# A change to a kernel

A Trainium2 kernel in Tile for eight cores. Each change is traced through the code before it is run; then its result is given, and at the end why.

## The inputs

From the reference program:

~~~python
kernel_name = 'mk_flamingo_gated_d1_seqx_r4_2a2c68'
~~~

The reference program's inputs, by name, type and shape, before any split over the cores:

~~~text
x: bfloat16 [4, 1024, 256]
ctx_1024: bfloat16 [4, 77, 256]
g_xattn: bfloat16 [1]
g_ffn: bfloat16 [1]
L0_xattn_W_q: bfloat16 [256, 256]
L0_xattn_b_q: bfloat16 [256]
L0_xattn_W_k: bfloat16 [256, 256]
L0_xattn_b_k: bfloat16 [256]
L0_xattn_W_v: bfloat16 [256, 256]
L0_xattn_b_v: bfloat16 [256]
L0_xattn_W_o: bfloat16 [256, 256]
L0_xattn_b_o: bfloat16 [256]
L0_ffn_ln_g: bfloat16 [256]
L0_ffn_ln_b: bfloat16 [256]
L0_ffn_Wr: bfloat16 [256, 7]
L0_ffn_W1: bfloat16 [7, 256, 1024]
L0_ffn_W3: bfloat16 [7, 256, 1024]
L0_ffn_W2: bfloat16 [7, 1024, 256]
L0_ffn_W1s: bfloat16 [256, 1024]
L0_ffn_W3s: bfloat16 [256, 1024]
L0_ffn_W2s: bfloat16 [1024, 256]
~~~

## The kernel

This version passes the check below.

~~~python
from concourse import mybir
from concourse.replica_groups import get_cc_xor_peer_info
import concourse.bass as bass
F32 = mybir.dt.float32
F16 = mybir.dt.float16
BF = mybir.dt.bfloat16
FR = mybir.dt.float32r
U32 = mybir.dt.uint32
AF = mybir.ActivationFunctionType
ALU = mybir.AluOpType
AX = mybir.AxisListType
B, S, D, T = 4, 1024, 256, 77
TP = 78
H, E, FF = 16, 7, 1024
CAPACITY = 732
EARLY = 6
EPS = 1e-5
GROUP = [list(range(8))]
NF = 2 * B * E
ET = mybir.EngineType
MANUAL = {ET.PE, ET.DVE, ET.Activation}
def input_shard_spec():
    return {}
def kernel(tc, ins, outs):
    nc = tc.nc
    out = outs[0]
    V, A, P, PE, SP = nc.vector, nc.scalar, nc.gpsimd, nc.tensor, nc.sync
    pid = nc.partition_id()
    with tc.sbuf_pool(name="const", bufs=1) as cp, tc.sbuf_pool(name="wts", bufs=1) as wp, tc.psum_pool(
        name="ps", bufs=1
    ) as ps:
        def bank(tag, dt=F32):
            return ps.tile([128, 512 if dt == F32 else 1024], dt, tag=tag, name="ps" + tag, bufs=2)
        def xbank(dt=F32):
            return bank("X", dt)
        ap_ctx = tc.sbuf_pool(name="attn", bufs=1)
        ap = ap_ctx.__enter__()
        order = tc.manual_schedule(engines=MANUAL | {ET.SP, ET.Pool})
        order.__enter__()
        xt = cp.tile([128, B, D], BF, name="xt")
        xv = ins["x"][:].rearrange("b (p c) d -> p b c d", c=8)
        ctx_sb = ap.tile([T, B, D], BF, name="ctx_sb")
        w_sb = {}
        for n in ("W_k", "W_q", "W_v", "W_o"):
            w_sb[n] = ap.tile([128, 2, D], BF, name=n)
        def load_w(n):
            SP.dma_start(out=w_sb[n][:], in_=ins["L0_xattn_" + n][:].rearrange("(k p) i -> p k i", p=128))
        brow = ap.tile([1, 2, H, 32], BF, name="brow")
        V.memset(brow[:, :, :, 16:32], 0.0)
        V.memset(brow[:, 0, :, 16:17], -4.0)
        rows = ap.tile([1, 4, D], BF, name="rows")
        gs = ap.tile([1, 2], BF, name="gs")
        idb = cp.tile([128, 128], BF, name="idb")
        P.memset(idb[:], 0.0)
        P.affine_select(out=idb[:], in_=idb[:], pattern=[[-1, 128]], base=0, channel_multiplier=1,
                        compare_op=ALU.not_equal, fill=1.0)
        SP.dma_start(out=ctx_sb[:], in_=ins["ctx_1024"][:].rearrange("b t d -> t b d"))
        load_w("W_k")
        A.dma_start(out=brow[:, 0, :, 0:16], in_=ins["L0_xattn_b_k"][:].rearrange("(o h d) -> o h d", o=1, d=16))
        A.dma_start(out=brow[:, 1, :, 0:16], in_=ins["L0_xattn_b_q"][:].rearrange("(o h d) -> o h d", o=1, d=16))
        for b in (0, 2):
            SP.dma_start(out=xt[:, b : b + 2].unsqueeze(2), in_=xv[:, b : b + 2, bass.ds(pid, 1), :])
        load_w("W_q")
        load_w("W_v")
        load_w("W_o")
        P.dma_start(out=rows[:, 2, :], in_=ins["L0_ffn_ln_g"][:].unsqueeze(0))
        P.dma_start(out=rows[:, 3, :], in_=ins["L0_ffn_ln_b"][:].unsqueeze(0))
        P.dma_start(out=rows[:, 0, :], in_=ins["L0_xattn_b_v"][:].unsqueeze(0))
        P.dma_start(out=gs[:, 0:1], in_=ins["g_xattn"][:].unsqueeze(0))
        P.dma_start(out=gs[:, 1:2], in_=ins["g_ffn"][:].unsqueeze(0))
        P.dma_start(out=rows[:, 1, :], in_=ins["L0_xattn_b_o"][:].unsqueeze(0))
        A.preload_act_table_set("exp_and_others")
        wr_sb = ap.tile([128, 2, E], BF, name="wr_sb")
        SP.dma_start(out=wr_sb[:], in_=ins["L0_ffn_Wr"].rearrange("(k p) e -> p k e", p=128))
        w1s = wp.tile([128, 2, FF], BF, name="w1s")
        w3s = wp.tile([128, 2, FF], BF, name="w3s")
        w2s = wp.tile([128, 8, D], BF, name="w2s")
        SP.dma_start(out=w1s[:], in_=ins["L0_ffn_W1s"].rearrange("(k p) f -> p k f", p=128))
        SP.dma_start(out=w3s[:], in_=ins["L0_ffn_W3s"].rearrange("(k p) f -> p k f", p=128))
        SP.dma_start(out=w2s[:], in_=ins["L0_ffn_W2s"].rearrange("(k p) d -> p k d", p=128))
        w1, w3, w2 = [], [], []
        def load_expert(e, pool):
            t1 = pool.tile([128, 2, FF], BF, name=f"w1_{e}")
            t3 = pool.tile([128, 2, FF], BF, name=f"w3_{e}")
            t2 = pool.tile([128, 8, D], BF, name=f"w2_{e}")
            SP.dma_start(out=t1[:], in_=ins["L0_ffn_W1"][e].rearrange("(k p) f -> p k f", p=128))
            SP.dma_start(out=t3[:], in_=ins["L0_ffn_W3"][e].rearrange("(k p) f -> p k f", p=128))
            SP.dma_start(out=t2[:], in_=ins["L0_ffn_W2"][e].rearrange("(k p) d -> p k d", p=128))
            w1.append(t1)
            w3.append(t3)
            w2.append(t2)
        for e in range(EARLY):
            load_expert(e, wp)
        mhalf = cp.tile([128, 2], F32, name="mhalf")
        P.memset(mhalf[:], -0.5)
        ones = cp.tile([128, 128], BF, name="ones")
        V.memset(ones[:], 1.0)
        wkT = ap.tile([128, 2, H, 32], BF, name="wkT")
        V.memset(wkT[:, :, :, 16:32], 0.0)
        wqT = ap.tile([128, 2, H, 32], FR, name="wqT")
        V.memset(wqT[:, :, :, 16:32].bitcast(F32), 0.0)
        ctxT = ap.tile([128, 2, B, TP], BF, name="ctxT")
        V.memset(ctxT[:, :, :, T:TP], 0.0)
        mps = [ap.tile([128, H, 32], F16, name=f"mp{i}") for i in range(2)]
        for m in mps:
            V.memset(m[:], 0.0)
        zrow = cp.tile([1, 512], BF, name="zrow")
        V.memset(zrow[:], 0.0)
        idf = cp.tile([128, 128], F32, name="idf")
        idh = cp.tile([128, 128], F16, name="idh")
        V.tensor_copy(idf[:], idb[:])
        V.tensor_copy(idh[:], idb[:])
        every = [cp.tile([128, 8, D], BF, name=f"every{b}") for b in range(B)]
        vh = ap.tile([T, B, H, 17], F16, name="vh")
        P.memset(vh[:, :, :, 16:17], 1.0)
        def transpose_w(n, p):
            for k in range(2):
                for o in range(2):
                    PE.transpose(p[:, k * 256 + o * 128 : k * 256 + o * 128 + 128],
                                 w_sb[n][:, o, k * 128 : k * 128 + 128], idb[:])
        cps = xbank(BF)
        cpv = cps[:, 0 : 2 * B * TP].rearrange("p (k b t) -> p k b t", k=2, b=B)
        for k in range(2):
            for b in range(B):
                PE.transpose(cpv[:, k, b, 0:T], ctx_sb[:, b, k * 128 : k * 128 + 128], idb[0:T, 0:T])
        for k in range(2):
            A.activation(ctxT[:, k, :, 0:T], cpv[:, k, :, 0:T], AF.Copy)
        p = xbank(BF)
        transpose_w("W_k", p)
        A.activation(wkT[:].rearrange("p k h d -> p (k h) d")[:, :, 0:16],
                     p[:, 0:512].rearrange("p (h d) -> p h d", d=16), AF.Copy)
        one = ones[0:1, 0:1]
        cv = cp.tile([128, 16], F32, name="cv")
        cvk = ap.tile([128, 4], F32, name="cvk")
        gz = cp.tile([128, 2], F32, name="gz")
        tg = cp.tile([128, 2], F32, name="tg")
        cvp = bank("Y")
        for i in range(2):
            for c in range(4):
                PE.matmul(cvp[:, 4 * i + c : 4 * i + c + 1], brow[:, i, 4 * c : 4 * c + 4, :].rearrange("o h d -> o (h d)"), one,
                          start=True, stop=True)
        A.activation(cvk[:], cvp[:, 0:4], AF.Copy, scale=0.25)
        A.activation(cv[:, 0:8], cvp[:, 0:8], AF.Copy)
        KA = ap.tile([128, 4, B, TP], FR, name="KA")
        kps = []
        for c in range(4):
            kp = bank("AB"[c % 2])
            for k in range(2):
                PE.matmul(kp[:, 0 : B * TP], wkT[:, k, 4 * c : 4 * c + 4, :].rearrange("p h d -> p (h d)"),
                          ctxT[:, k].rearrange("p b t -> p (b t)"), start=(k == 0), stop=(k == 1))
            kps.append(kp)
            if c < 2:
                A.activation(KA[:, c].rearrange("p b t -> p (b t)"), kp[:, 0 : B * TP], AF.Identity,
                             bias=cvk[:, c : c + 1], scale=0.25)
        p = xbank(BF)
        transpose_w("W_q", p)
        A.activation(wqT[:].rearrange("p k h d -> p (k h) d")[:, :, 0:16],
                     p[:, 0:512].rearrange("p (h d) -> p h d", d=16), AF.Copy)
        wvT = ap.tile([128, 2, D], BF, name="wvT")
        woT = ap.tile([128, 2, D], FR, name="woT")
        p = xbank(BF)
        transpose_w("W_v", p)
        A.activation(wvT[:].rearrange("p k d -> p (k d)"), p[:, 0:512], AF.Copy)
        st = ap.tile([128, B, 6], F32, name="st")
        mv = ap.tile([128, B, 2], F32, name="mv")
        rstd = ap.tile([128, B], F32, name="rstd")
        xn = ap.tile([128, B, D], F32, name="xn")
        xnT = ap.tile([128, 2, 512], FR, name="xnT")
        QA = ap.tile([128, 4, 512], FR, name="QA")
        def stats(hf):
            for b in (2 * hf, 2 * hf + 1):
                V.bn_stats(st[:, b], xt[:, b])
            for b in (2 * hf, 2 * hf + 1):
                V.bn_aggr(mv[:, b], st[:, b])
            bs = slice(2 * hf, 2 * hf + 2)
            V.tensor_scalar(rstd[:, bs], mv[:, bs, 1], EPS, None, op0=ALU.add)
            P.tensor_tensor(rstd[:, bs], rstd[:, bs], mhalf[:], op=ALU.pow)
        def normed(hf):
            for b in (2 * hf, 2 * hf + 1):
                V.tensor_scalar(xn[:, b], xt[:, b], mv[:, b, 0:1], rstd[:, b : b + 1], op0=ALU.subtract, op1=ALU.mult)
        def normedT(hf):
            hs = slice(256 * hf, 256 * hf + 256)
            two = [xbank(), xbank()]
            for b in (2 * hf, 2 * hf + 1):
                for k in range(2):
                    PE.transpose(two[k][:, (b % 2) * 128 : (b % 2) * 128 + 128], xn[:, b, k * 128 : k * 128 + 128], idf[:])
            A.activation(xnT[:, 0, hs], two[0][:, 0:256], AF.Copy)
            V.tensor_copy(xnT[:, 1, hs], two[1][:, 0:256])
        def queries(hf):
            hs = slice(256 * hf, 256 * hf + 256)
            for c2 in range(2):
                qp = xbank() if hf else bank("AB"[c2])
                for c in (2 * c2, 2 * c2 + 1):
                    for k in range(2):
                        PE.matmul(qp[:, (c % 2) * 256 : (c % 2) * 256 + 256],
                                  wqT[:, k, 4 * c : 4 * c + 4, :].rearrange("p h d -> p (h d)"), xnT[:, k, hs],
                                  start=(k == 0), stop=(k == 1))
                for c in (2 * c2, 2 * c2 + 1):
                    src = qp[:, (c % 2) * 256 : (c % 2) * 256 + 256]
                    if c2:
                        V.tensor_scalar(QA[:, c, hs], src, cv[:, 4 + c : 5 + c], None, op0=ALU.add)
                    else:
                        A.activation(QA[:, c, hs], src, AF.Identity, bias=cv[:, 4 + c : 5 + c])
        def columns():
            p = bank("Y")
            for i, r in enumerate((2, 3, 0)):
                for k in range(2):
                    PE.matmul(p[:, 2 * i + k : 2 * i + k + 1], rows[:, r, 128 * k : 128 * k + 128], one, start=True, stop=True)
            PE.matmul(p[:, 6:8], ones[0:1, :], gs[:], start=True, stop=True)
            A.activation(cv[:, 8:16], p[:, 0:8], AF.Copy)
            A.activation(gz[:], p[:, 0:2], AF.Copy, scale=(1.0 + EPS) ** -0.5)
            A.activation(tg[:], cv[:, 14:16], AF.Tanh)
        def values():
            for b2 in range(2):
                vp = bank("Y")
                for b in (2 * b2, 2 * b2 + 1):
                    for k in range(2):
                        PE.matmul(vp[0:T, (b % 2) * 256 : (b % 2) * 256 + 256], ctxT[:, k, b, 0:T], wvT[:, k],
                                  start=(k == 0), stop=(k == 1))
                vv = vp[0:T, :].rearrange("p (b h d) -> p (b h) d", b=2, d=16)
                vhv = vh[:, 2 * b2 : 2 * b2 + 2].rearrange("p b h d -> p (b h) d")[:, :, 0:16]
                A.activation(vhv, vv, AF.Copy)
        bvB = ap.tile([128, 2, 128], FR, name="bvB")
        xb = ap.tile([128, B, D], F32, name="xb")
        bias_sb = ap.tile([128, D], F32, name="bias_sb")
        def prep_wo():
            p = xbank(BF)
            transpose_w("W_o", p)
            A.activation(woT[:].rearrange("p k d -> p (k d)"), p[:, 0:512], AF.Copy)
        def prep_o():
            p = xbank()
            for k in range(2):
                PE.matmul(p[:, 0:D], bvB[:, k], woT[:, k], start=(k == 0), stop=False)
            PE.matmul(p[:, 0:D], ones[0:1, :], rows[:, 1, :], start=False, stop=True)
            A.activation(bias_sb[:], p[:, 0:D], AF.Copy, scale=tg[:, 0:1])
            for b in range(B):
                P.tensor_tensor(xb[:, b], xt[:, b], bias_sb[:], op=ALU.add)
        gwr = ap.tile([128, 2, 8], F32, name="gwr")
        g12 = ap.tile([128, 2, 16], FR, name="g12")
        bB = ap.tile([128, 2, 128], BF, name="bB")
        br8 = ap.tile([128, 8], F32, name="br8")
        iota = cp.tile([128, 128], BF, name="iota")
        iota7 = cp.tile([128, E], F32, name="iota7")
        tri = cp.tile([128, 128], BF, name="tri")
        ramp = cp.tile([128, 16], BF, name="ramp")
        below = cp.tile([128, 8], BF, name="below")
        tb = cp.tile([128, 8, 128], BF, name="tb")
        def prep_pool():
            P.tensor_copy(bvB[:], cv[:, 12:14].unsqueeze(2).to_broadcast([128, 2, 128]))
            P.memset(gwr[:], 0.0)
            P.iota(iota7[:], pattern=[[1, E]], base=0, channel_multiplier=0, allow_small_or_imprecise_dtypes=True)
            for k in range(2):
                P.tensor_scalar(gwr[:, k, 0:E], wr_sb[:, k], gz[:, k : k + 1], None, op0=ALU.mult)
            P.tensor_copy(g12[:, :, 0:8], gwr[:])
            P.tensor_tensor(g12[:, :, 8:16], gwr[:], g12[:, :, 0:8].bitcast(F32), op=ALU.subtract)
            P.tensor_copy(bB[:], cv[:, 10:12].unsqueeze(2).to_broadcast([128, 2, 128]))
        def prep_router():
            p = xbank()
            for k in range(2):
                PE.matmul(p[:, 0:E], bB[:, k], wr_sb[:, k], start=(k == 0), stop=(k == 1))
            V.memset(br8[:, E:8], -1e30)
            V.tensor_copy(br8[:, 0:E], p[:, 0:E])
        def prep_positions():
            for t in every:
                P.memset(t[:], 0.0)
            P.memset(tri[:], 1.0)
            P.affine_select(out=tri[:], in_=tri[:], pattern=[[1, 128]], base=0, channel_multiplier=-1,
                            compare_op=ALU.is_gt, fill=0.0)
            P.iota(iota[:], pattern=[[1, 128]], base=1, channel_multiplier=0, allow_small_or_imprecise_dtypes=True)
            P.memset(ramp[:, 0:8], 1.0)
            P.memset(ramp[:, 8:16], 0.0)
            P.tensor_copy(below[:], ramp[:, bass.ds(8 - pid, 8)])
            P.tensor_tensor(tb[:], idb[:].unsqueeze(1).to_broadcast([128, 8, 128]),
                            below[:].unsqueeze(2).to_broadcast([128, 8, 128]), op=ALU.mult)
            P.tensor_tensor(tb[:], tb[:], tri[:].unsqueeze(1).to_broadcast([128, 8, 128]), op=ALU.add)
        X1 = cp.tile([128, B, D], F32, name="X1")
        st2 = ap.tile([128, B, 6], F32, name="st2")
        mv2 = ap.tile([128, B, 2], F32, name="mv2")
        rstd2 = ap.tile([128, B], F32, name="rstd2")
        nmr = ap.tile([128, B], F32, name="nmr")
        zb = cp.tile([128, B, D], BF, name="zb")
        hT = cp.tile([128, 2, 512], BF, name="hT")
        lg = ap.tile([128, B, 8], F32, name="lg")
        top = cp.tile([128, B, 8], F32, name="top")
        tix = ap.tile([128, B, 8], U32, name="tix")
        oh = cp.tile([128, 2, B, E], BF, name="oh")
        live = {}
        def s1(b, r, tag="A"):
            two = [bank(tag), bank(tag)]
            for c in range(4):
                for i in (2 * r, 2 * r + 1):
                    PE.matmul(two[i % 2][:, TP * c : TP * c + TP], QA[32 * i : 32 * i + 16, c, 128 * b : 128 * b + 128],
                              KA[32 * i : 32 * i + 16, c, b, :], start=True, stop=True)
            with nc.allow_low_precision(reason="the max is rounded to float16"):
                for i in (2 * r, 2 * r + 1):
                    V.tensor_reduce(mps[b % 2][:, :, 16].rearrange("p (c i) -> p i c", i=4)[:, i],
                                    two[i % 2][:, 0 : 4 * TP].rearrange("p (c t) -> p c t", t=TP)[:, :, 0:T],
                                    axis=AX.X, op=ALU.max)
        def mt(b):
            p = bank("Y", F16)
            for c in range(4):
                PE.transpose(p[:, 128 * c : 128 * c + 128], mps[b % 2][:, 4 * c : 4 * c + 4, :].rearrange("p h d -> p (h d)"), idh[:])
            q2 = ap.tile([128, 4, 128], FR, name="q2", tag="q2", bufs=2)
            V.tensor_tensor(q2[:], p[:, 0:512].rearrange("p (c t) -> p c t", c=4),
                            QA[:, :, 128 * b : 128 * b + 128].bitcast(F32), op=ALU.add)
            live["q2", b] = q2
            live["PT", b] = ap.tile([T, 4, 4, 128], F16, name="PT", tag="PT", bufs=2)
        def s2(b, r):
            q2, PT = live["q2", b], live["PT", b]
            two = [bank("B"), bank("B")]
            for c in range(4):
                for i in (2 * r, 2 * r + 1):
                    PE.matmul(two[i % 2][0:T, 128 * c : 128 * c + 128], KA[32 * i : 32 * i + 17, c, b, 0:T],
                              q2[32 * i : 32 * i + 17, c, :], start=True, stop=True)
            for i in (2 * r, 2 * r + 1):
                A.activation(PT[:, i].rearrange("p c t -> p (c t)"), two[i % 2][0:T], AF.Exp)
        def pv(b, r):
            PT = live["PT", b]
            if r == 0:
                live["pv", b] = bank("Y")
            for i in (2 * r, 2 * r + 1):
                for c in range(4):
                    h = 4 * c + i
                    o = live["pv", b][:, 17 * h : 17 * h + 17]
                    PE.matmul(o, PT[:, i, c, :], vh[:, b, h, :], start=True, stop=True)
        def norm(b):
            n = live["pv", b][:, 0 : 16 * 17].rearrange("p (h d) -> p h d", d=17)
            rec = ap.tile([128, H], F32, name="rec", tag="rec", bufs=2)
            at = ap.tile([128, H, 16], F32, name="at", tag="at", bufs=2)
            V.reciprocal(rec[:], n[:, :, 16])
            V.tensor_tensor(at[:], n[:, :, 0:16], rec[:].unsqueeze(2).to_broadcast([128, H, 16]), op=ALU.mult)
            live["at", b] = at
        def trans(b):
            at = live["at", b]
            p = xbank()
            for k in range(2):
                PE.transpose(p[:, 128 * k : 128 * k + 128], at[:, 8 * k : 8 * k + 8].rearrange("p h d -> p (h d)"), idf[:])
            aT = ap.tile([128, 2, 128], FR, name="aT", tag="aT", bufs=2)
            A.activation(aT[:].rearrange("p k t -> p (k t)"), p[:, 0:256], AF.Copy)
            live["aT", b] = aT
        def proj(b):
            aT = live["aT", b]
            p = xbank()
            for k in range(2):
                PE.matmul(p[:, 0:D], aT[:, k], woT[:, k], start=(k == 0), stop=(k == 1))
            V.scalar_tensor_tensor(X1[:, b], p[:, 0:D], tg[:, 0:1], xb[:, b], op0=ALU.mult, op1=ALU.add)
            V.bn_stats(st2[:, b], X1[:, b])
            V.bn_aggr(mv2[:, b], st2[:, b])
            V.tensor_scalar(rstd2[:, b : b + 1], mv2[:, b, 1:2], EPS * EPS / (1.0 + EPS), None, op0=ALU.add)
            P.tensor_tensor(rstd2[:, b : b + 1], rstd2[:, b : b + 1], mhalf[:, 0:1], op=ALU.pow)
            if b < 2:
                P.tensor_tensor(nmr[:, b : b + 1], mv2[:, b, 0:1], rstd2[:, b : b + 1], op=ALU.mult)
                P.tensor_scalar(nmr[:, b : b + 1], nmr[:, b : b + 1], -1.0, None, op0=ALU.mult)
        def zed(b):
            z = ap.tile([128, D], F32, name="z", tag="z", bufs=2)
            if b < 2:
                A.activation(z[:], X1[:, b], AF.Identity, scale=rstd2[:, b : b + 1], bias=nmr[:, b : b + 1])
            else:
                V.tensor_scalar(z[:], X1[:, b], mv2[:, b, 0:1], rstd2[:, b : b + 1], op0=ALU.subtract, op1=ALU.mult)
            P.tensor_copy(zb[:, b], z[:])
            live["z", b] = z
        def zedT(b):
            z = live["z", b]
            p = xbank()
            for k in range(2):
                PE.transpose(p[:, 128 * k : 128 * k + 128], z[:, 128 * k : 128 * k + 128], idf[:])
            z1 = ap.tile([128, 2, 128], FR, name="z1", tag="z1", bufs=2)
            z2 = ap.tile([128, 2, 128], FR, name="z2", tag="z2", bufs=2)
            z1f = z1[:].rearrange("p k t -> p (k t)")
            A.activation(z1f, p[:, 0:256], AF.Copy)
            V.tensor_tensor(z2[:].rearrange("p k t -> p (k t)"), p[:, 0:256], z1f.bitcast(F32), op=ALU.subtract)
            for k in range(2):
                P.tensor_scalar(hT[:, k, 128 * b : 128 * b + 128], z1[:, k].bitcast(F32), gz[:, k : k + 1], cv[:, 10 + k : 11 + k],
                                op0=ALU.mult, op1=ALU.add)
            live["zz", b] = z1, z2
        def route(b):
            z1, z2 = live["zz", b]
            lgp = xbank()
            for k in range(2):
                PE.matmul(lgp[:, 0:16], z1[:, k], g12[:, k], start=(k == 0), stop=False, skip_group_check=True)
                PE.matmul(lgp[:, 0:8], z2[:, k], g12[:, k, 0:8], start=False, stop=(k == 1), skip_group_check=True)
            live["lgp", b] = lgp
        def topk(*bs):
            for b in bs:
                V.tensor_tensor(lg[:, b], live["lgp", b][:, 0:8], br8[:], op=ALU.add)
            for b in bs:
                V.tensor_tensor(lg[:, b], live["lgp", b][:, 8:16], lg[:, b], op=ALU.add)
            for b in bs:
                V.max(top[:, b], lg[:, b])
            for b in bs:
                V.max_index(tix[:, b], top[:, b], lg[:, b])
            for b in bs:
                V.tensor_tensor(oh[:, :, b, :], tix[:, b, 0:2].unsqueeze(2).to_broadcast([128, 2, E]),
                                iota7[:].unsqueeze(1).to_broadcast([128, 2, E]), op=ALU.is_equal)
        stats(0)
        stats(1)
        normed(0)
        for c in (2, 3):
            V.tensor_scalar(KA[:, c].rearrange("p b t -> p (b t)"), kps[c][:, 0 : B * TP], cv[:, c : c + 1], 0.25,
                            op0=ALU.add, op1=ALU.mult)
        us = cp.tile([128, 8, 512], BF, name="us")
        def shared_mm(hf, j, part=None):
            hs = slice(256 * hf, 256 * hf + 256)
            if part != 1:
                live["sh", j] = bank("A"), bank("B")
            pa, pb = live["sh", j]
            for w, p in ((w1s, pa), (w3s, pb))[0 if part is None else part : 2 if part is None else part + 1]:
                for f in (2 * j, 2 * j + 1):
                    for k in range(2):
                        PE.matmul(p[:, 256 * (f % 2) : 256 * (f % 2) + 256], w[:, k, f * 128 : f * 128 + 128], hT[:, k, hs],
                                  start=(k == 0), stop=(k == 1))
        def shared_act(hf, j):
            hs = slice(256 * hf, 256 * hf + 256)
            pa, pb = live["sh", j]
            sg = cp.tile([128, 512], BF, name="sg", tag="sg", bufs=3)
            A.activation(sg[:], pa[:], AF.Silu)
            V.tensor_tensor(us[:, 2 * j : 2 * j + 2, hs], sg[:].rearrange("p (f t) -> p f t", f=2),
                            pb[:].rearrange("p (f t) -> p f t", f=2), op=ALU.mult)
        normedT(0)
        normed(1)
        queries(0)
        normedT(1)
        s1(0, 0)
        s1(0, 1, "B")
        values()
        columns()
        prep_wo()
        mt(0)
        s1(1, 0)
        prep_pool()
        for b in range(B):
            s2(b, 0)
            if b + 1 < B:
                s1(b + 1, 1)
            if b == 0:
                queries(1)
            if b >= 1:
                pv(b - 1, 1)
                norm(b - 1)
            s2(b, 1)
            if b >= 3:
                zed(b - 3)
            if b + 1 < B:
                mt(b + 1)
            if b >= 2:
                proj(b - 2)
            if b == 0:
                prep_o()
                prep_positions()
            if b == 1:
                prep_router()
            if b + 2 < B:
                s1(b + 2, 0)
            if b >= 1:
                trans(b - 1)
            if b >= 3:
                zedT(b - 3)
            pv(b, 0)
            if b >= 3:
                route(b - 3)
        pv(3, 1)
        norm(3)
        proj(2)
        trans(3)
        topk(0)
        zed(1)
        zedT(1)
        A.preload_act_table_set("silu_and_others")
        proj(3)
        zed(2)
        route(1)
        zedT(2)
        shared_mm(0, 0, 0)
        zed(3)
        zedT(3)
        route(2)
        topk(1)
        route(3)
        topk(2, 3)
        shared_mm(0, 0, 1)
        shared_mm(0, 1)
        shared_act(0, 0)
        shared_act(0, 1)
        shared_mm(0, 2)
        order.__exit__(None, None, None)
        gate = cp.tile([128, 2, B], F32, name="gate")
        gd = cp.tile([128, B], F32, name="gd")
        oa = cp.tile([128, 8, NF], BF, name="oa")
        ohf = oh[:].rearrange("p k b e -> p (k b e)")
        with tc.collective(replica_groups=GROUP, shared_outs=[oa[:]], sems=1) as cc:
            (recv,) = cc.sems
            cc.remote_dma_broadcast_einops(oa[:], ohf, remote_sem=recv, repeat="R p f -> S p R f")
            cc.wait_inc(recv, 16, acquire=[oa[:]])
        ap_ctx.__exit__(None, None, None)
        fp_ctx = tc.sbuf_pool(name="ffn", bufs=1, reuse_waits="tile")
        fp = fp_ctx.__enter__()
        for e in range(EARLY, E):
            load_expert(e, fp)
        V.tensor_tensor(gd[:], top[:, :, 0], top[:, :, 1], op=ALU.subtract)
        A.activation(gd[:], gd[:], AF.Tanh, scale=0.5)
        V.tensor_scalar(gate[:, 0], gd[:], 0.5, 0.5, op0=ALU.mult, op1=ALU.add)
        V.tensor_scalar(gate[:, 1], gd[:], -0.5, 0.5, op0=ALU.mult, op1=ALU.add)
        cnt = fp.tile([128, NF], BF, name="cnt")
        def positions():
            with nc.allow_low_precision(reason="small integers"):
                V.tensor_reduce(cnt[:], oa[:].rearrange("p c f -> p f c"), axis=AX.X, op=ALU.add)
            pp = xbank()
            for c in range(8):
                PE.matmul(pp[:, 0:NF], tb[:, c], oa[:, c], start=(c == 0), stop=False, skip_group_check=True)
            for s in range(1, 8):
                PE.matmul(pp[:, E * s : NF], ones[:], cnt[:, 0 : NF - E * s], start=False, stop=(s == 7), skip_group_check=True)
            kp2 = fp.tile([128, 2, B, E], BF, name="kp2")
            V.scalar_tensor_tensor(kp2[:].rearrange("p k b e -> p (k b e)"), pp[:, 0:NF], float(CAPACITY), ohf,
                                   op0=ALU.is_lt, op1=ALU.mult)
            kk = fp.tile([128, B, E], BF, name="kk")
            V.tensor_tensor(kk[:], kp2[:, 0], kp2[:, 1], op=ALU.add)
            kkf = kk[:].rearrange("p b e -> p (b e)")
            lp = xbank()
            PE.matmul(lp[:, 0 : B * E], tri[:], kkf, start=True, stop=False, skip_group_check=True)
            for s in range(1, 4):
                PE.matmul(lp[:, E * s : B * E], ones[:], kkf[:, 0 : (B - s) * E], start=False, stop=(s == 3), skip_group_check=True)
            loc = fp.tile([128, B, E], F32, name="loc")
            V.scalar_tensor_tensor(loc[:].rearrange("p b e -> p (b e)"), lp[:, 0 : B * E], 1.0, kkf, op0=ALU.add, op1=ALU.mult)
            return kp2, loc
        def slot_gates(kp2):
            gk2 = fp.tile([128, 2, B, E], F32, name="gk2")
            gk = fp.tile([128, B, E], BF, name="gk")
            V.tensor_tensor(gk2[:], kp2[:], gate[:].unsqueeze(3).to_broadcast([128, 2, B, E]), op=ALU.mult)
            V.tensor_tensor(gk[:], gk2[:, 0], gk2[:, 1], op=ALU.add)
            return gk
        def silu_mul(dst, pa, pb):
            sg = fp.tile([128, 512], BF, name="sg", tag="sg", bufs=3)
            A.activation(sg[:], pa, AF.Silu)
            V.tensor_tensor(dst, sg[:], pb, op=ALU.mult)
        dm = fp.tile([128, B, E, 128], BF, name="dm")
        dT = fp.tile([128, E, 512], BF, name="dT")
        he = fp.tile([128, 2, E, 128], BF, name="he")
        gsl = fp.tile([128, E], F32, name="gsl")
        def onehots(e):
            V.tensor_tensor(dm[:, :, e, :], iota[:].unsqueeze(1).to_broadcast([128, B, 128]),
                            loc[:, :, e].unsqueeze(2).to_broadcast([128, B, 128]), op=ALU.is_equal)
        def dispatch(e0, n):
            p = xbank()
            for k in range(2):
                for b in range(B):
                    PE.matmul(p[:, 256 * k : 256 * k + n * 128], zb[:, b, k * 128 : k * 128 + 128],
                              dm[:, b, e0 : e0 + n, :].rearrange("p e c -> p (e c)"), start=(b == 0), stop=(b == B - 1))
            for k in range(2):
                V.tensor_scalar(he[:, k, e0 : e0 + n, :].rearrange("p e c -> p (e c)"), p[:, 256 * k : 256 * k + n * 128],
                                gz[:, k : k + 1], cv[:, 10 + k : 11 + k], op0=ALU.mult, op1=ALU.add)
        def slots(e0, n):
            p = xbank(BF)
            for e in range(e0, e0 + n):
                for b in range(B):
                    PE.transpose(p[:, (e - e0) * 512 + b * 128 : (e - e0) * 512 + b * 128 + 128], dm[:, b, e, :], idb[:])
            V.tensor_copy(dT[:, e0 : e0 + n].rearrange("p e t -> p (e t)"), p[:, 0 : 512 * n])
            p = xbank()
            for e in range(e0, e0 + n):
                for b in range(B):
                    PE.matmul(p[:, e - e0 : e - e0 + 1], dm[:, b, e, :], gk[:, b, e : e + 1], start=(b == 0), stop=(b == B - 1))
            V.tensor_copy(gsl[:, e0 : e0 + n], p[:, 0:n])
        def up(e, half):
            if half == 0:
                live["ue", e] = fp.tile([128, 8, 128], BF, name="ue", tag="ue", bufs=2)
            ue = live["ue", e]
            pa, pb = bank("A"), bank("B")
            for w, p in ((w1[e], pa), (w3[e], pb)):
                for i in range(4):
                    f = 4 * half + i
                    for k in range(2):
                        PE.matmul(p[:, i * 128 : i * 128 + 128], w[:, k, f * 128 : f * 128 + 128], he[:, k, e, :],
                                  start=(k == 0), stop=(k == 1))
            silu_mul(ue[:, 4 * half : 4 * half + 4, :].rearrange("p f c -> p (f c)"), pa[:], pb[:])
        def down(e):
            ue = live["ue", e]
            yp = xbank()
            for f in range(8):
                PE.matmul(yp[:, 0:D], ue[:, f], w2[e][:, f], start=(f == 0), stop=(f == 7))
            ye = fp.tile([128, D], BF, name=f"ye{e}")
            A.activation(ye[:], yp[:, 0:D], AF.Copy, scale=gsl[:, e : e + 1])
            live["ye", e] = ye
        def combine(b):
            acc = bank("Y")[:, 0:D]
            for f in range(8):
                PE.matmul(acc, us[:, f, b * 128 : b * 128 + 128], w2s[:, f], start=(f == 0), stop=False)
            for e in range(E):
                PE.matmul(acc, dT[:, e, b * 128 : b * 128 + 128], live["ye", e][:], start=False, stop=(e == E - 1))
            V.scalar_tensor_tensor(fin[b][:], acc, tg[:, 1:2], X1[:, b], op0=ALU.mult, op1=ALU.add)
        fin = [fp.tile([128, D], BF, name=f"fin{b}") for b in range(B)]
        gather = tc.collective(replica_groups=GROUP, shared_outs=[t[:] for t in every], sems=B)
        cc = gather.__enter__()
        def send():
            for arm in tc.SwitchCoreId([ET.Pool]):
                rank = arm.logical % 8
                peer = get_cc_xor_peer_info(arm.logical, rank, node_id_4=arm.node_id_4)
                for b in range(B):
                    cc.remote_dma(every[b][:, rank, :], fin[b][:], remote_sem=cc.sems[b], pid=peer.peer_pid,
                                  routing_id=peer.peer_routing_id, dma_engine_mask=peer.peer_dma_mask)
                if rank == 0:
                    inc = sum(get_cc_xor_peer_info(arm.logical + r, r, node_id_4=arm.node_id_4).peer_dma_mask.bit_count()
                              for r in range(8))
                    for b in range(B):
                        cc.wait_inc(cc.sems[b], inc, acquire=[every[b][:]])
            for b in range(B):
                SP.dma_start(out=out[b].rearrange("(p c) d -> p c d", c=8), in_=every[b][:])
        with tc.manual_schedule(engines=MANUAL):
            shared_act(0, 2)
            shared_mm(0, 3)
            shared_act(0, 3)
            shared_mm(1, 0)
            shared_act(1, 0)
            shared_mm(1, 1)
            shared_act(1, 1)
            kp2, loc = positions()
            shared_mm(1, 2)
            onehots(0)
            shared_mm(1, 3)
            dispatch(0, 1)
            shared_act(1, 2)
            shared_act(1, 3)
            onehots(1)
            onehots(2)
            gk = slot_gates(kp2)
            up(0, 0)
            dispatch(1, 2)
            up(0, 1)
            slots(0, 1)
            onehots(3)
            for e in range(1, E + 1):
                if e < E:
                    up(e, 0)
                    if e + 3 < E:
                        onehots(e + 3)
                    up(e, 1)
                if e % 2 == 0 and e + 1 < E:
                    dispatch(e + 1, min(2, E - e - 1))
                down(e - 1)
                if e % 2 == 1 and e < E:
                    slots(e, 2)
            for b in range(B):
                combine(b)
        send()
        gather.__exit__(None, None, None)
        fp_ctx.__exit__(None, None, None)
~~~

## The check

Each version is built for the chip and then run in the instruction-level simulator with its race detector on. The run must end, and the outputs must be finite and agree with the reference within bounds. A version can fail by a data race, a semaphore race, a deadlock, NaN or inf, wrong values, a read of memory that it has not written, or a refusal by the build. The simulator fills memory that was never written with NaN and refuses most reads of bytes that still belong to an earlier tile. Tile gives a tile its slot at its first write; tiles of one tag take their slots in the order in which the code first writes them, while other ready work may be reordered; a deadlock over slots is found when the kernel is built. The race detector takes semaphore waits and drains, with what follows from them, as order. Queue order serves between TensorE's matmuls and transposes, except in the row-tile case below; on another engine it does not order a compute instruction's write after an earlier compute instruction's read, whatever the distance. It also counts as data races, when nothing orders them, two engines on one PSUM bank and 32-partition quadrant, reads included; two matmuls from different row tiles of one tiling mode into one bank and quadrant; and two Pool instructions in which different Q7 cores both read or both write the same 16 partitions, the cores being counted from each operand's start partition. A wait on an engine's compute instruction covers its earlier compute instructions. Most reads of SBUF or PSUM bytes last written under another tensor's name are refused, padding included.

## Change 1, to the kernel above

~~~diff
--- before.py
+++ after.py
@@ -261,8 +261,6 @@
             V.memset(br8[:, E:8], -1e30)
             V.tensor_copy(br8[:, 0:E], p[:, 0:E])
         def prep_positions():
-            for t in every:
-                P.memset(t[:], 0.0)
             P.memset(tri[:], 1.0)
             P.affine_select(out=tri[:], in_=tri[:], pattern=[[1, 128]], base=0, channel_multiplier=-1,
                             compare_op=ALU.is_gt, fill=0.0)
@@ -338,37 +336,39 @@
             aT = ap.tile([128, 2, 128], FR, name="aT", tag="aT", bufs=2)
             A.activation(aT[:].rearrange("p k t -> p (k t)"), p[:, 0:256], AF.Copy)
             live["aT", b] = aT
-        def proj(b):
+        def proj_mm(b):
             aT = live["aT", b]
-            p = xbank()
+            p = live["proj", b] = xbank()
             for k in range(2):
                 PE.matmul(p[:, 0:D], aT[:, k], woT[:, k], start=(k == 0), stop=(k == 1))
-            V.scalar_tensor_tensor(X1[:, b], p[:, 0:D], tg[:, 0:1], xb[:, b], op0=ALU.mult, op1=ALU.add)
+        def proj_out(b):
+            V.scalar_tensor_tensor(X1[:, b], live["proj", b][:, 0:D], tg[:, 0:1], xb[:, b], op0=ALU.mult, op1=ALU.add)
             V.bn_stats(st2[:, b], X1[:, b])
             V.bn_aggr(mv2[:, b], st2[:, b])
             V.tensor_scalar(rstd2[:, b : b + 1], mv2[:, b, 1:2], EPS * EPS / (1.0 + EPS), None, op0=ALU.add)
             P.tensor_tensor(rstd2[:, b : b + 1], rstd2[:, b : b + 1], mhalf[:, 0:1], op=ALU.pow)
-            if b < 2:
-                P.tensor_tensor(nmr[:, b : b + 1], mv2[:, b, 0:1], rstd2[:, b : b + 1], op=ALU.mult)
-                P.tensor_scalar(nmr[:, b : b + 1], nmr[:, b : b + 1], -1.0, None, op0=ALU.mult)
         def zed(b):
             z = ap.tile([128, D], F32, name="z", tag="z", bufs=2)
-            if b < 2:
-                A.activation(z[:], X1[:, b], AF.Identity, scale=rstd2[:, b : b + 1], bias=nmr[:, b : b + 1])
-            else:
-                V.tensor_scalar(z[:], X1[:, b], mv2[:, b, 0:1], rstd2[:, b : b + 1], op0=ALU.subtract, op1=ALU.mult)
+            V.tensor_scalar(z[:], X1[:, b], mv2[:, b, 0:1], rstd2[:, b : b + 1], op0=ALU.subtract, op1=ALU.mult)
             P.tensor_copy(zb[:, b], z[:])
             live["z", b] = z
-        def zedT(b):
+        def zedT(b, on_act=True):
             z = live["z", b]
             p = xbank()
             for k in range(2):
                 PE.transpose(p[:, 128 * k : 128 * k + 128], z[:, 128 * k : 128 * k + 128], idf[:])
             z1 = ap.tile([128, 2, 128], FR, name="z1", tag="z1", bufs=2)
+            z1f = z1[:].rearrange("p k t -> p (k t)")
+            if on_act:
+                A.activation(z1f, p[:, 0:256], AF.Copy)
+            else:
+                V.tensor_copy(z1f, p[:, 0:256])
+            live["zp", b] = p, z1
+        def rest(b):
+            p, z1 = live["zp", b]
             z2 = ap.tile([128, 2, 128], FR, name="z2", tag="z2", bufs=2)
-            z1f = z1[:].rearrange("p k t -> p (k t)")
-            A.activation(z1f, p[:, 0:256], AF.Copy)
-            V.tensor_tensor(z2[:].rearrange("p k t -> p (k t)"), p[:, 0:256], z1f.bitcast(F32), op=ALU.subtract)
+            V.tensor_tensor(z2[:].rearrange("p k t -> p (k t)"), p[:, 0:256], z1[:].rearrange("p k t -> p (k t)").bitcast(F32),
+                            op=ALU.subtract)
             for k in range(2):
                 P.tensor_scalar(hT[:, k, 128 * b : 128 * b + 128], z1[:, k].bitcast(F32), gz[:, k : k + 1], cv[:, 10 + k : 11 + k],
                                 op0=ALU.mult, op1=ALU.add)
@@ -399,23 +399,31 @@
             V.tensor_scalar(KA[:, c].rearrange("p b t -> p (b t)"), kps[c][:, 0 : B * TP], cv[:, c : c + 1], 0.25,
                             op0=ALU.add, op1=ALU.mult)
         us = cp.tile([128, 8, 512], BF, name="us")
-        def shared_mm(hf, j, part=None):
-            hs = slice(256 * hf, 256 * hf + 256)
-            if part != 1:
-                live["sh", j] = bank("A"), bank("B")
-            pa, pb = live["sh", j]
-            for w, p in ((w1s, pa), (w3s, pb))[0 if part is None else part : 2 if part is None else part + 1]:
-                for f in (2 * j, 2 * j + 1):
-                    for k in range(2):
-                        PE.matmul(p[:, 256 * (f % 2) : 256 * (f % 2) + 256], w[:, k, f * 128 : f * 128 + 128], hT[:, k, hs],
-                                  start=(k == 0), stop=(k == 1))
-        def shared_act(hf, j):
-            hs = slice(256 * hf, 256 * hf + 256)
-            pa, pb = live["sh", j]
+        def sh_mm(b, j, part):
+            if part == 0:
+                tag = "AB"[j]
+                live["sh", b, j] = bank(tag), bank(tag)
+            p, w = live["sh", b, j][part], (w1s, w3s)[part]
+            for i in range(4):
+                f = 4 * j + i
+                for k in range(2):
+                    PE.matmul(p[:, 128 * i : 128 * i + 128], w[:, k, f * 128 : f * 128 + 128],
+                              hT[:, k, 128 * b : 128 * b + 128], start=(k == 0), stop=(k == 1))
+        def sh_act(b, j):
+            pa, pb = live["sh", b, j]
             sg = cp.tile([128, 512], BF, name="sg", tag="sg", bufs=3)
             A.activation(sg[:], pa[:], AF.Silu)
-            V.tensor_tensor(us[:, 2 * j : 2 * j + 2, hs], sg[:].rearrange("p (f t) -> p f t", f=2),
-                            pb[:].rearrange("p (f t) -> p f t", f=2), op=ALU.mult)
+            V.tensor_tensor(us[:, 4 * j : 4 * j + 4, 128 * b : 128 * b + 128], sg[:].rearrange("p (f t) -> p f t", f=4),
+                            pb[:].rearrange("p (f t) -> p f t", f=4), op=ALU.mult)
+        def sh(b, j):
+            sh_mm(b, j, 0)
+            sh_mm(b, j, 1)
+        def sh_down(b):
+            live["shd", b] = acc = bank("Y")[:, 0:D]
+            for f in range(8):
+                PE.matmul(acc, us[:, f, b * 128 : b * 128 + 128], w2s[:, f], start=(f == 0), stop=(f == 7))
+        def sh_add(b):
+            V.scalar_tensor_tensor(X1[:, b], live["shd", b], tg[:, 1:2], X1[:, b], op0=ALU.mult, op1=ALU.add)
         normedT(0)
         normed(1)
         queries(0)
@@ -428,60 +436,74 @@
         mt(0)
         s1(1, 0)
         prep_pool()
-        for b in range(B):
+        for b in range(3):
             s2(b, 0)
-            if b + 1 < B:
-                s1(b + 1, 1)
+            s1(b + 1, 1)
             if b == 0:
                 queries(1)
             if b >= 1:
                 pv(b - 1, 1)
                 norm(b - 1)
             s2(b, 1)
-            if b >= 3:
-                zed(b - 3)
-            if b + 1 < B:
-                mt(b + 1)
-            if b >= 2:
-                proj(b - 2)
+            mt(b + 1)
             if b == 0:
                 prep_o()
                 prep_positions()
             if b == 1:
                 prep_router()
+            if b == 2:
+                proj_mm(0)
+                proj_out(0)
             if b + 2 < B:
                 s1(b + 2, 0)
             if b >= 1:
                 trans(b - 1)
-            if b >= 3:
-                zedT(b - 3)
             pv(b, 0)
-            if b >= 3:
-                route(b - 3)
+        s2(3, 0)
+        zed(0)
+        pv(2, 1)
+        norm(2)
+        s2(3, 1)
+        proj_mm(1)
+        proj_out(1)
+        zedT(0, on_act=False)
+        rest(0)
+        trans(2)
+        pv(3, 0)
+        zed(1)
+        A.preload_act_table_set("silu_and_others")
+        route(0)
         pv(3, 1)
         norm(3)
-        proj(2)
+        proj_mm(2)
+        sh_mm(0, 0, 0)
+        proj_out(2)
         trans(3)
-        topk(0)
-        zed(1)
         zedT(1)
-        A.preload_act_table_set("silu_and_others")
-        proj(3)
+        rest(1)
+        sh_mm(0, 0, 1)
+        proj_mm(3)
+        proj_out(3)
         zed(2)
+        sh_act(0, 0)
         route(1)
+        sh_mm(0, 1, 0)
         zedT(2)
-        shared_mm(0, 0, 0)
         zed(3)
+        rest(2)
+        sh_mm(0, 1, 1)
         zedT(3)
+        rest(3)
         route(2)
-        topk(1)
+        sh_act(0, 1)
+        sh_mm(1, 0, 0)
+        topk(0, 1)
         route(3)
         topk(2, 3)
-        shared_mm(0, 0, 1)
-        shared_mm(0, 1)
-        shared_act(0, 0)
-        shared_act(0, 1)
-        shared_mm(0, 2)
+        sh_mm(1, 0, 1)
+        sh(1, 1)
+        sh_act(1, 0)
+        sh_act(1, 1)
         order.__exit__(None, None, None)
         gate = cp.tile([128, 2, B], F32, name="gate")
         gd = cp.tile([128, B], F32, name="gd")
@@ -491,6 +513,8 @@
             (recv,) = cc.sems
             cc.remote_dma_broadcast_einops(oa[:], ohf, remote_sem=recv, repeat="R p f -> S p R f")
             cc.wait_inc(recv, 16, acquire=[oa[:]])
+        for t in every:
+            P.memset(t[:], 0.0)
         ap_ctx.__exit__(None, None, None)
         fp_ctx = tc.sbuf_pool(name="ffn", bufs=1, reuse_waits="tile")
         fp = fp_ctx.__enter__()
@@ -581,10 +605,8 @@
             live["ye", e] = ye
         def combine(b):
             acc = bank("Y")[:, 0:D]
-            for f in range(8):
-                PE.matmul(acc, us[:, f, b * 128 : b * 128 + 128], w2s[:, f], start=(f == 0), stop=False)
             for e in range(E):
-                PE.matmul(acc, dT[:, e, b * 128 : b * 128 + 128], live["ye", e][:], start=False, stop=(e == E - 1))
+                PE.matmul(acc, dT[:, e, b * 128 : b * 128 + 128], live["ye", e][:], start=(e == 0), stop=(e == E - 1))
             V.scalar_tensor_tensor(fin[b][:], acc, tg[:, 1:2], X1[:, b], op0=ALU.mult, op1=ALU.add)
         fin = [fp.tile([128, D], BF, name=f"fin{b}") for b in range(B)]
         gather = tc.collective(replica_groups=GROUP, shared_outs=[t[:] for t in every], sems=B)
@@ -604,22 +626,27 @@
             for b in range(B):
                 SP.dma_start(out=out[b].rearrange("(p c) d -> p c d", c=8), in_=every[b][:])
         with tc.manual_schedule(engines=MANUAL):
-            shared_act(0, 2)
-            shared_mm(0, 3)
-            shared_act(0, 3)
-            shared_mm(1, 0)
-            shared_act(1, 0)
-            shared_mm(1, 1)
-            shared_act(1, 1)
+            sh(2, 0)
+            sh_down(0)
+            sh_act(2, 0)
+            sh(2, 1)
+            sh_add(0)
+            sh_act(2, 1)
+            sh_down(1)
+            sh_add(1)
+            sh(3, 0)
+            sh_act(3, 0)
             kp2, loc = positions()
-            shared_mm(1, 2)
+            sh(3, 1)
             onehots(0)
-            shared_mm(1, 3)
+            sh_act(3, 1)
+            sh_down(2)
             dispatch(0, 1)
-            shared_act(1, 2)
-            shared_act(1, 3)
             onehots(1)
             onehots(2)
+            sh_add(2)
+            sh_down(3)
+            sh_add(3)
             gk = slot_gates(kp2)
             up(0, 0)
             dispatch(1, 2)
~~~

### Trace

1. The diff, hunk by hunk.
- `prep_positions`: drops the Pool memsets of the four `every` tiles.
- `proj` becomes `proj_mm` (X bank, PE) and `proj_out` (DVE plus the Pool `pow`). `nmr` is no longer written.
- `zed` always runs on DVE. `zedT` takes `on_act`, and `rest` holds the `z2` subtract and the `hT` writes.
- `shared_mm`/`shared_act` become `sh_mm`/`sh_act` per 128-token block: j=0 uses two A banks, j=1 two B banks. `sh_down` takes a Y bank and `sh_add` updates `X1[:, b]` in place.
- The attention loop runs 3 trips with a hand-written tail. `topk` is called as `topk(0, 1)` and `topk(2, 3)`.
- The `every` memsets move to after the first collective.
- `combine` loses the shared matmuls, and `start` moves to e == 0.
- The final manual block is re-interleaved.

2. Moved memsets. `every[b]` is now zeroed on Pool after `cc.wait_inc(recv, 16, acquire=[oa[:]])`. Could a peer's `cc.remote_dma(every[b][:, rank, :], ...)` land before the memset? The memset precedes `gather = tc.collective(..., shared_outs=[t[:] for t in every], ...)` in the code, and `every` is named as a shared output there, so the memset is a traced earlier writer of that output. The internals of the ready signal are not printed; nothing printed shows a fault.

3. Arithmetic of the in-place add. `sh_add` computes `X1 = shared * tg[:, 1:2] + X1`, and `combine` computes `acc * tg[:, 1:2] + X1`. The sum equals the old one. Does a statistic or `zed` read the changed X1? `sh_add(0)` stands in the last manual block, after every `bn_stats` and `zed`. Values agree. In `combine`, `start=(e == 0)` opens the group in its own Y bank, and e = 6 closes it.

4. Shapes and indices of `sh_mm`. i runs 0..3 and f = 4j+i, giving 0..7 over both j. Columns `128*i` to `128*i+128` fill 512 fp32, one bank. `us[:, 4*j : 4*j+4, 128*b : 128*b+128]` is [128, 4, 128], matching `sg` rearranged with f=4. Each group runs its k=0, k=1 pair before the next group starts, so one group's clearing of the bits, as the Trainium skill's PSUM page describes, does not hit an open group. This closes.

5. A and B slots. Each tag has `bufs=2`, and 4 tags of 2 banks use all 8 banks.
- `sh(0,0)` holds A,A; `sh(0,1)` holds B,B.
- `sh_mm(1,0,0)` wants A and stands after `sh_act(0,0)`; `sh(1,1)` wants B and stands after `sh_act(0,1)`.
- In the last block, `sh(2,0)` follows `sh_act(1,0)`, `sh(2,1)` follows `sh_act(1,1)`, `sh(3,0)` follows `sh_act(2,0)`, and `sh(3,1)` follows `sh_act(2,1)`.
- `up(0,0)` follows both acts of block 3.
No wait on these two tags points forward in code order.

6. Y slots. First trip: `mt(1)`, then `pv(0,0)`. Middle trip: `mt(2)` needs `mt(1)` freed by the DVE add into `q2`, and `pv(1,0)` needs `pv(0)` freed by `norm(0)`. Last trip: `mt(3)`, `pv(2,0)`. Tail: `pv(3,0)` follows `norm(2)`. Later `sh_down(2)` follows `sh_add(0)`, `sh_down(3)` follows `sh_add(1)`, and `combine(0)` follows `sh_add(2)`. All wait backwards.

7. `PT` and `q2` slots. `PT(3)` is first written in `s2(3, 0)` and needs `PT(1)` freed by `pv(1, 1)`, which stands in trip b=2. `q2(3)` is written in `mt(3)`, after `s2(1, 1)`. Closed.

8. X slots. Tail order of first writes on PE, after `trans(1)` of the last trip: `proj_mm(1)`, `zedT(0)`, `trans(2)`, `route(0)`, `proj_mm(2)`, `trans(3)`, `zedT(1)`, `proj_mm(3)`, `route(1)`, `zedT(2)`, `zedT(3)`, `route(2)`, `route(3)`. Who releases each?
- A `trans` bank is freed by the ACT copy.
- A `proj_mm` bank is freed by the DVE `scalar_tensor_tensor` of `proj_out`.
- A `zedT` bank is freed by its copy and by the DVE subtract of `rest`.
- A `route` bank is freed only by `topk`, whose two reads of `live["lgp", b]` are on DVE.
The question is when the `route(0)` bank is released. The only reader is `topk(0, 1)`, which stands after `rest(3)`, `route(2)` and `sh_mm(1, 0, 0)`.

9. Following X with the slots called x0 and x1. Put `lgp(0)` in x0. Suppose the most lenient rule, that any free slot may be taken.
- `proj_mm(2)` uses x1, freed by `proj_out(2)`.
- `trans(3)` uses x1, freed by the ACT copy.
- `zedT(1)` uses x1, freed by `rest(1)`.
- `proj_mm(3)` uses x1, freed by `proj_out(3)`.
- `route(1)` puts `lgp(1)` in x1.
- `zedT(2)` now asks for an X bank: x0 holds `lgp(0)` and x1 holds `lgp(1)`, both live until `topk(0, 1)`.
A strict rotation would be worse: `trans(3)` would already want x0.

10. Can `topk(0, 1)` run before `zedT(2)`? This code lies inside `order = tc.manual_schedule(engines=MANUAL | {ET.SP, ET.Pool})`, and MANUAL contains `ET.DVE` and `ET.PE`, so DVE keeps the code order. On DVE the lines before `topk(0, 1)` include `rest(2)`, whose `V.tensor_tensor(z2..., p[:, 0:256], ...)` reads the bank that `zedT(2)` writes. So `topk(0, 1)` comes after `rest(2)`, `rest(2)` needs the transposes of `zedT(2)`, those need an X slot, and both X slots need `topk(0, 1)`. The cycle has no exit. PE cannot help by moving `route(1)` after `zedT(2)`, since tiles of one tag are first written in code order.

11. Cross-check against the old order, which must not show the same cycle. There `topk(0)` stood after `trans(3)`, before `zedT(1)` and `route(1)`. Between `route(1)` and `topk(1)` only `lgp(1)` was held, and `zedT(2)`, `zedT(3)` and `route(2)` passed one after another through the other slot. `route(2)` took that slot, and `topk(1)` followed with no further X request in between. So at most one undrained `lgp` stood in the way of a transpose. The difference is exactly the merged `topk(0, 1)`.

12. Remaining places. `zedT(0, on_act=False)` writes `z1` (float32r) through a DVE copy from PSUM, one PSUM input, legal. `rest` reads one PSUM tensor and one SBUF tensor, legal. The `z` tag has two slots: `zed(2)` needs `z(0)` freed by `zedT(0)` and the Pool copy, both earlier. `z1` has two slots: `zedT(2)` needs `z1(0)` freed by `route(0)` and the Pool `hT` writes, earlier. `A.preload_act_table_set("silu_and_others")` follows the last Exp in `s2(3, 1)`.

13. Weighing. Steps 2 to 7 and 12 show no fault, and the values agree. Steps 8 to 10 give a slot cycle on PSUM tag X that holds for every choice of slot, because two undrained router banks fill both buffers before `zedT(2)`. Such a cycle is found when the kernel is built, before any simulated data matter. The forecast is a deadlock.

Verdict before the run: it deadlocks (chance of passing: 3 in 100).

### Result

The version deadlocked.

~~~text
concourse.bass_interp.DeadlockException: Deadlock detected!
Tile psX_859 (needed by I-860, InstMatmult from kernel.py::359) is waiting for a slot of tag 'X' of pool 'ps' (bufs=2); all of that tag's slots are held by psX_773, psX_844.
If the tiles on a line above must be live at the same time, raise bufs= for their tag or give some of them another tag.
Core 0, ins I-861, InstMatmult from kernel.py::359 deadlocked waiting for instruction I-860, InstMatmult from kernel.py::359 to start in instruction I-861
Core 0, ins I-863, InstActivation from kernel.py::363 deadlocked waiting for instruction I-860, InstMatmult from kernel.py::359 to complete in instruction I-863
Core 0, ins I-863, InstActivation from kernel.py::363 deadlocked waiting for instruction I-861, InstMatmult from kernel.py::359 to complete in instruction I-863
Core 0, ins I-868, InstTensorTensor from kernel.py::370 deadlocked waiting for instruction I-860, InstMatmult from kernel.py::359 to complete in instruction I-868
Core 0, ins I-868, InstTensorTensor from kernel.py::370 deadlocked waiting for instruction I-861, InstMatmult from kernel.py::359 to complete in instruction I-868
Core 0, ins I-868, InstTensorTensor from kernel.py::370 deadlocked waiting for instruction I-863, InstActivation from kernel.py::363 to complete in instruction I-868
Core 0, ins I-869, InstTensorScalarPtr from kernel.py::373 deadlocked waiting for instruction I-863, InstActivation from kernel.py::363 to complete in instruction I-869
Core 0, ins I-870, InstTensorScalarPtr from kernel.py::373 deadlocked waiting for instruction I-863, InstActivation from kernel.py::363 to complete in instruction I-870
Core 0, ins I-870, InstTensorScalarPtr from kernel.py::373 deadlocked waiting for instruction I-869, InstTensorScalarPtr from kernel.py::373 to start in instruction I-870
Core 0, ins I-871, InstMatmult from kernel.py::410 deadlocked waiting fo
~~~

## Trying a fix

Steps 8 to 10 found it. The waiting psX_859, first written by I-860, is the `zedT(2)` bank; I-868 is the subtract of `rest(2)`. psX_773 and psX_844 are `lgp(0)` and `lgp(1)`. One must be drained before `zedT(2)`, so `topk(0)` needs an earlier DVE place.

~~~diff
--- before.py
+++ after.py
@@ -480,4 +480,5 @@
         proj_out(2)
         trans(3)
+        topk(0)
         zedT(1)
         rest(1)
@@ -498,5 +499,5 @@
         sh_act(0, 1)
         sh_mm(1, 0, 0)
-        topk(0, 1)
+        topk(1)
         route(3)
         topk(2, 3)
~~~

`topk(0)` now needs only `route(0)` and `br8`, both earlier, and frees its bank before `route(1)`. With `lgp(1)` held, `zedT(2)`, `zedT(3)` and `route(2)` pass through the other slot; `topk(1)` then frees one for `route(3)`. No tile is added. The A, B and Y banks and the two-slot `z`, `z1` and `z2` tags still wait backwards. The remaining risk is the moved `every` memsets, whose order before the peers' writes the build error hid. Chance of passing: 88 in 100.

The patched version passed the check.

The pass confirms that draining `lgp(0)` before `route(1)` cures the deadlock; the patched version was not run on a chip. It gives up only the merged pass over blocks 0 and 1. The forecast's "needs only `route(0)` and `br8`" is false: `topk` also reads `iota7`, which `prep_pool` writes earlier. Draining block 1 before `zedT(2)` is another possible place, untested. The moved memsets pass, but no run tested them alone.

## Why change 1 failed

An X slot comes free only after the tile's last reader, and tag X has two. DVE is in `MANUAL` and keeps the code order, so a drain placed behind `rest(2)` cannot free the slot that `zedT(2)` needs. Code and message together give the rule. The kernel before the change ran `topk(0)` before `route(1)`, so only one undrained `lgp` stood before the transposes.

On a chip. The build stops while the instructions are being ordered, so no program exists and nothing reaches a chip.

The trace in hindsight. Steps 8 to 10 decided it and hold. Step 11's comparison with the old order recounts correctly, and it also showed where a drain of block 0 could stand.

Step 2 rested on ready-signal internals that are not printed; the patched version leaves those memsets where the change put them and passes, which settles that doubt for the check. Steps 3 to 7 and 12 name no fault, and the patched version keeps the code they cleared. Step 10's reading of `MANUAL` as fixed DVE order fits the deadlock, since adds of block 0 run earlier would have freed a slot; the printed part of the message shows no DVE order itself.

To carry over. When a reordering merges or delays the reads that drain PSUM tiles, walk that tag's slots in first-write order and check that no request falls while every slot waits for a reader that a fixed-order engine keeps behind an instruction that needs the requested tile.
